# A change to a kernel

A Trainium2 kernel in Tile for eight cores. Each change is traced through the code before it is run; then its result is given, and at the end why.

## The inputs

From the reference program:

~~~python
kernel_name = 'mk_conv_preact_d1_conv_nhwc256_90a124'
_drawn_inputs = setup_float32
def setup_float32(seed: int = 0):
    np.random.seed(seed)
    _w = jnp.asarray
    def _rec_inputs():
        import jax
        import jax.numpy as jnp
        _gk = jax.random.key(0)
        x = -0.0003929 + 0.9999 * jax.random.normal(jax.random.fold_in(_gk, 1), (16, 64, 64, 256), jnp.float32)
        return x
    x = _rec_inputs()
    def _L0_conv_setup():
        import jax, jax.numpy as jnp
        import numpy as np
        B, H, W, C = (16, 64, 64, 256)
        key = jax.random.key(0)
        k1, k2, k3 = jax.random.split(key, 3)
        x = jax.random.normal(k1, (B, H, W, C), dtype=jnp.float32)
        W_qkv = jax.random.normal(k2, (C, 3 * C), dtype=jnp.float32) / np.sqrt(C)
        W_out = jax.random.normal(k3, (C, C), dtype=jnp.float32) / np.sqrt(C)
        b_out = jnp.zeros((C,), dtype=jnp.float32)
        return {'x': x, 'W_qkv': W_qkv, 'W_out': W_out, 'b_out': b_out}
    _L0_conv_all = _L0_conv_setup()
    _L0_conv_in = {k: v for k, v in _L0_conv_all.items() if k in ('W_qkv', 'W_out', 'b_out', )}
    del _L0_conv_all
    return {
        "x": x,
        "L0_conv_W_qkv": _L0_conv_in["W_qkv"],
        "L0_conv_W_out": _L0_conv_in["W_out"],
        "L0_conv_b_out": _L0_conv_in["b_out"],
    }
def setup_float32(seed=0):
    import zlib
    import numpy as np
    out = dict(_drawn_inputs(seed))
    spreads = {'L0_conv_b_out': (0.0, 0.1)}
    factors = {}
    for name, (base, spread) in spreads.items():
        noise = np.random.default_rng([zlib.crc32(name.encode()), seed]).standard_normal(out[name].shape)
        drawn = base * np.exp(spread * noise) if base else spread * noise
        out[name] = jnp.asarray(drawn.astype(out[name].dtype))
    for name, factor in factors.items():
        out[name] = (out[name] * factor).astype(out[name].dtype)
    return out
def setup_inputs():
    return {k: jnp.asarray(v).astype(jnp.bfloat16) for k, v in setup_float32(0).items()}
~~~

## The kernel

This version passes the check below.

~~~python
import re
import ml_dtypes
import numpy as np
from concourse import bass, mybir
from concourse.libnrt import PhysicalAddress, logical_to_physical_core_id
from concourse.replica_groups import get_dma_mask_from_physical
GROUPS = [list(range(8))]
WAVES = [4] * 8
LAND = 6
HALVES = 2
PIECES = tuple((i, i + 1) for i in range(7))
DEPTH = 4
BF = mybir.dt.bfloat16
F32 = mybir.dt.float32
ALU = mybir.AluOpType
ACTF = mybir.ActivationFunctionType
WARM = 15
LO, HI = 1e-20, 1e20
def _order():
    o = []
    text = """d0 warm tr00 tr01 x3 wa x3 sa0 s0 g0 tr10 x2 tr11 x3 d1 h100 bprep0 wb x2 w0 h101 b11 k00 sa1 k01 tr20 s1 g1 t00
        t01 send0 y0 d2 bprep1 w1 tr21 k10 bpreq0 b20 k11 b21 c00 c10 c20 ca0 t10 sa2 s2 g2 c30 t11 fh000 cb0 fh010 fh001
        send1 o000 bprep2 fh011 o001 f01 w2 z000 tr30 o010 k20 o011 z001 bpreq1 tr31 c01 c11 k21 h300 h301 c21 bpreq2 t20 h310 c31
        t21 send2 z010 z011 h311 sa3 ca1 cb1 f10 s3 g3 o10 f11 o11 tr40 bprep3 w3 c02 c12 z10 h400 tr41 h401"""
    last = len(WAVES) - 1
    for i in range(2, last + 1):
        p, n, q, u = i - 1, i + 1, i + 2, i + 3
        text += f" k{n}0" * (n <= last) + f" c0{i}" * (i > 2) + f" h{q}10 h{q}11 sa{q}" * (q <= last) + f" k{n}1" * (n <= last)
        text += f" c1{i}" * (i > 2) + " q" * (i == last) + f" s{q} g{q}" * (q <= last) + f" tr{u}0" * (u <= last)
        text += f" c2{i}" + f" bpreq{n} t{n}0" * (n <= last) + f" c3{i}" + f" t{n}1 send{n}" * (n <= last)
        text += f" h{u}00 h{u}01" * (u <= last) + f" z{p}1 ca{i} cb{i}" + f" bprep{q} w{q}" * (q <= last)
        text += f" f{i}0 o{i}0 f{i}1" + f" tr{u}1" * (u <= last) + f" o{i}1"
        text += f" z{i}0"
    text += f" v z{last}1 end"
    for s in text.split():
        m = re.fullmatch(r"(warm|end|wa|wb|sa|ca|cb|fh|send|bprep|bpreq|tr|c|[ktfodbxwhsgzyqvp])(\d*)", s)
        name, digits = m.groups()
        if name == "c":
            name, digits = "c" + digits[0], digits[1:]
        o.append((name, int(digits)) if name == "x" else (name, *(int(d) for d in digits)))
    return o
ORDER = _order()
def input_shard_spec():
    return {}
def _phys(arm, rank):
    chip0 = arm.logical - arm.logical % 8
    return logical_to_physical_core_id(chip0 + rank, arm.node_id_4, trn_type="TRN2")
def _fallback(tc, xrows, orows, *, ident, gmat, wqkv, wqT, wvo, wqs, bout, ones, ident2):
    nc = tc.nc
    X = mybir.AxisListType.X
    with (
        tc.sbuf_pool(name="fx", bufs=1) as fx,
        tc.sbuf_pool(name="fs", bufs=2) as fs,
        tc.psum_pool(name="fp", bufs=2) as fp,
        tc.psum_pool(name="fT", bufs=1) as fT,
        tc.For_i(0, 16, 1) as b,
    ):
        xt = fx.tile([128, 32, 258], BF, name="fxt")
        xT = fx.tile([128, 2, 4096], BF, name="fxT")
        kT = fx.tile([128, 2, 4096], F32, name="fkT")
        eT = fx.tile([128, 2, 4096], BF, name="feT")
        ex = fx.tile([128, 32, 256], BF, name="fex")
        res = fx.tile([128, 32, 256], BF, name="fres")
        nc.vector.memset(xt[:, :, 255:257], 1.0)
        nc.sync.dma_start(
            out=xt[:, :, 0:256], in_=xrows[bass.ds(b * 4096, 4096), :].rearrange("(p t) c -> p t c", t=32)
        )
        for j in range(32):
            ps = fp.tile([128, 2, 128], BF, name="fa")
            for cc in range(2):
                nc.tensor.transpose(ps[:, cc, :], xt[:, j, cc * 128 : (cc + 1) * 128], ident[:])
            nc.scalar.copy(xT[:, :, j * 128 : (j + 1) * 128], ps[:])
        bs = fs.tile([128, 2, 8, 6], F32, name="fbs")
        st = fs.tile([128, 2, 3], F32, name="fst")
        gst = fs.tile([128, 2, 3], F32, name="fgst")
        a = fs.tile([128, 2], F32, name="fa2")
        for cc in range(2):
            for h in range(8):
                nc.vector.bn_stats(bs[:, cc, h, :], xT[:, cc, h * 512 : (h + 1) * 512])
            nc.vector.bn_aggr(st[:, cc, 0:2], bs[:, cc, :, :].rearrange("p k s -> p (k s)"))
        nc.vector.tensor_tensor(st[:, :, 2], st[:, :, 0], st[:, :, 0], ALU.mult)
        ps = fp.tile([128, 2, 3], F32, name="fb")
        nc.tensor.matmul(
            ps[:].rearrange("p c s -> p (c s)"), lhsT=gmat[:], rhs=st[:].rearrange("p c s -> p (c s)"),
            start=True, stop=True,
        )
        nc.vector.tensor_copy(gst[:], ps[:])
        nc.vector.tensor_tensor(a[:], gst[:, :, 0], gst[:, :, 0], ALU.mult)
        nc.vector.tensor_tensor(a[:], gst[:, :, 2], a[:], ALU.subtract)
        nc.vector.tensor_tensor(a[:], gst[:, :, 1], a[:], ALU.add)
        nc.vector.tensor_scalar(a[:], a[:], 0.0, 1e-5, ALU.max, ALU.add)
        nc.scalar.activation(a[:], a[:], ACTF.Ln)
        nc.scalar.activation(a[:], a[:], ACTF.Exp, scale=-0.5)
        wk = fs.tile([128, 2, 256], BF, name="fwk")
        nm = fs.tile([128, 2], F32, name="fnm")
        mb = fs.tile([128, 2, 2], BF, name="fmb")
        bw = fs.tile([128, 2, 256], F32, name="fbw")
        nc.vector.tensor_scalar(nm[:], gst[:, :, 0], -1.0, None, ALU.mult)
        nc.vector.tensor_copy(mb[:, :, 0], gst[:, :, 0])
        nc.vector.tensor_scalar(mb[:, :, 1], mb[:, :, 0], -1.0, None, ALU.mult)
        for cc in range(2):
            nc.vector.tensor_scalar(wk[:, cc, :], wqkv[:, cc, 256:512], a[:, cc : cc + 1], None, ALU.mult)
            nc.vector.tensor_scalar(bw[:, cc, :], wqs[:], nm[:, cc : cc + 1], a[:, cc : cc + 1], ALU.mult, ALU.mult)
        mx = fs.tile([128, 2, 9], F32, name="fmx")
        for dc in range(2):
            for h in range(8):
                ps = fp.tile([128, 512], F32, name="fb")
                for cc in range(2):
                    nc.tensor.matmul(
                        ps[:], lhsT=wk[:, cc, dc * 128 : (dc + 1) * 128], rhs=xT[:, cc, h * 512 : (h + 1) * 512],
                        start=cc == 0, stop=cc == 1,
                    )
                nc.vector.tensor_copy(kT[:, dc, h * 512 : (h + 1) * 512], ps[:])
                nc.vector.reduce_max(mx[:, dc, h : h + 1], kT[:, dc, h * 512 : (h + 1) * 512], X)
            nc.vector.reduce_max(mx[:, dc, 8:9], mx[:, dc, 0:8], X)
            nc.vector.tensor_scalar(mx[:, dc, 8:9], mx[:, dc, 8:9], -1.0, None, ALU.mult)
            for h in range(8):
                nc.scalar.activation(
                    eT[:, dc, h * 512 : (h + 1) * 512], kT[:, dc, h * 512 : (h + 1) * 512], ACTF.Exp,
                    bias=mx[:, dc, 8:9],
                )
        for j in range(32):
            ps = fp.tile([128, 2, 128], BF, name="fa")
            for dc in range(2):
                nc.tensor.transpose(ps[:, dc, :], eT[:, dc, j * 128 : (j + 1) * 128], ident[:])
            nc.scalar.copy(ex[:, j, :].rearrange("p (d f) -> p d f", d=2), ps[:])
        rc = fs.tile([128, 2], F32, name="frc")
        tn = fs.tile([128, 2, 256], BF, name="ftn")
        for dc in range(2):
            T = fT.tile([128, 257], F32, name=f"fT{dc}")
            for j in range(32):
                nc.tensor.matmul(
                    T[:], lhsT=ex[:, j, dc * 128 : (dc + 1) * 128], rhs=xt[:, j, 0:257], start=j == 0, stop=j == 31
                )
            nc.vector.reciprocal(rc[:, dc : dc + 1], T[:, 256:257])
            nc.vector.tensor_scalar(tn[:, dc, :], T[:, 0:256], rc[:, dc : dc + 1], None, ALU.mult)
        rt = fs.tile([128, 2, 256], BF, name="frt")
        m2 = fs.tile([128, 2, 256], BF, name="fm2")
        bias = fs.tile([128, 256], F32, name="fbias")
        ps = fp.tile([128, 2, 256], F32, name="fb")
        for cc in range(2):
            for dc in range(2):
                nc.tensor.matmul(
                    ps[:, cc, :], lhsT=tn[:, dc, cc * 128 : (cc + 1) * 128], rhs=wqT[:, dc, :],
                    start=dc == 0, stop=dc == 1,
                )
        for cc in range(2):
            nc.vector.scalar_tensor_tensor(rt[:, cc, :], ps[:, cc, :], a[:, cc : cc + 1], bw[:, cc, :], ALU.mult, ALU.add)
        ps = fp.tile([128, 2, 256], F32, name="fb")
        for qc in range(2):
            for cc in range(2):
                nc.tensor.matmul(
                    ps[:, qc, :], lhsT=rt[:, cc, qc * 128 : (qc + 1) * 128], rhs=wvo[:, cc, :],
                    start=cc == 0, stop=cc == 1,
                )
        for qc in range(2):
            nc.vector.scalar_tensor_tensor(
                m2[:, qc, :], ps[:, qc, :], a[:, qc : qc + 1], ident2[:, qc, :], ALU.mult, ALU.add
            )
        ps = fp.tile([128, 256], F32, name="fb")
        nc.tensor.matmul(ps[:], lhsT=ones[0:1, 0:128], rhs=bout[:], start=True, stop=False)
        for i, rhs in ((0, ident2), (1, m2)):
            for qc in range(2):
                nc.tensor.matmul(
                    ps[:], lhsT=mb[:, qc, i : i + 1].to_broadcast([128, 128]), rhs=rhs[:, qc, :],
                    start=False, stop=i == 1 and qc == 1,
                )
        nc.scalar.copy(bias[:], ps[:])
        for j in range(32):
            ps = fp.tile([128, 256], F32, name="fb")
            for cc in range(2):
                nc.tensor.matmul(
                    ps[:], lhsT=xT[:, cc, j * 128 : (j + 1) * 128], rhs=m2[:, cc, :], start=cc == 0, stop=cc == 1
                )
            nc.vector.tensor_tensor(res[:, j, :], ps[:], bias[:], ALU.add)
        nc.sync.dma_start(
            out=orows[bass.ds(b * 4096, 4096), :].rearrange("(p t) c -> p t c", t=32), in_=res[:]
        )
def kernel(tc, ins, outs):
    nc = tc.nc
    x = ins["x"]
    out = outs[0]
    xrows = x.rearrange("b h w c -> (b h w) c")
    orows = out.rearrange("b h w c -> (b h w) c")
    pid = nc.sync.partition_id()
    gs = sorted({g for g in WAVES})
    ident_np = np.eye(128, dtype=np.float32).astype(ml_dtypes.bfloat16)
    g_np = np.kron(np.eye(16), np.ones((8, 8)) / 8.0).astype(np.float32)
    sel_np = np.zeros((8, 48, 4 * len(gs)), np.float32)
    for gi, g in enumerate(gs):
        for p in range(8):
            for r in range(8):
                if r // g == p // g:
                    for s in range(6):
                        sel_np[p, r * 6 + s, gi * 4 + s // 3 * 2 + min(s % 3, 1)] = 1.0 / g
    ident_d = nc.inline_tensor(ident_np, name="ident_c")
    g_d = nc.inline_tensor(g_np, name="gmat_c")
    sel_d = nc.inline_tensor(sel_np.reshape(8 * 48, 4 * len(gs)), name="sel_c")
    waves = []
    b0 = 0
    for g in WAVES:
        waves.append((g, b0, 4096 // g, 8 // g))
        b0 += 8 // g
    assert b0 == 16
    wave_first = []
    n = 0
    for g, b, n_w, nch in waves:
        wave_first.append(n)
        n += nch
    nw = len(waves)
    E = mybir.EngineType
    with tc.sbuf_pool(name="const", bufs=1) as cp:
        ident = cp.tile([128, 128], BF, name="ident")
        gmat = cp.tile([128, 128], F32, name="gmat")
        wqkv = cp.tile([128, 2, 768], BF, name="wqkv")
        wout = cp.tile([128, 2, 256], BF, name="wout")
        sel = cp.tile([48, 4 * len(gs)], F32, name="sel")
        bout = cp.tile([1, 256], BF, name="bout")
        ones = cp.tile([128, 512], BF, name="ones")
        ident2 = cp.tile([128, 2, 256], BF, name="ident2")
        wqT = cp.tile([128, 2, 256], BF, name="wqT")
        wvT = cp.tile([128, 2, 256], BF, name="wvT")
        wvo = cp.tile([128, 2, 256], BF, name="wvo")
        wqs = cp.tile([128, 256], F32, name="wqs")
        flag = cp.tile([1, 1], mybir.dt.int32, name="flag")
        with (
            tc.sbuf_pool(name="big", bufs=1) as bp,
            tc.sbuf_pool(name="xp", bufs=16) as xp,
            tc.sbuf_pool(name="xq", bufs=7) as xq,
            tc.sbuf_pool(name="wp", bufs=2) as wp,
            tc.sbuf_pool(name="ep", bufs=2) as ep,
            tc.sbuf_pool(name="op", bufs=4) as op,
            tc.psum_pool(name="pt", bufs=2) as pt,
            tc.psum_pool(name="pm", bufs=2) as pm,
            tc.psum_pool(name="pT", bufs=1) as pT,
        ):
            stl = [bp.tile([48, 128], F32, name=f"stl{w}") for w in range(nw)]
            tls = [
                bp.tile([128, g - 1, 2, 257], BF, name=f"tl{w}") if g > 1 else None
                for w, (g, b, n_w, nch) in enumerate(waves)
            ]
            lands = [bp.tile([128, 7, 1024], BF, name=f"land{i}") for i in range(LAND)]
            rland = bp.tile([128, 16], F32, name="rland")
            rall = bp.tile([128, 16], F32, name="rall")
            nc.gpsimd.memset(rland[:], 1.0)
            shared = [t[:] for t in (rland, *stl, *(t for t in tls if t is not None), *lands)]
            scratch = nc.dram_tensor("gate_scratch", [nw, 2], BF)
            xn, xT = [], []
            def load_chunk(w, k):
                g, b, n_w, nch = waves[w]
                t = xp.tile([128, 4, 258], BF, name="xn")
                nc.gpsimd.memset(t[:, :, 255:257], 1.0)
                src = xrows[bass.ds(pid * n_w + (b * 4096 + k * 512), 512), :]
                nc.sync.dma_start(out=t[:, :, 0:256], in_=src.rearrange("(p t) c -> p t c", t=4))
                xn.append(t)
            def load(i):
                if i == 0:
                    nc.scalar.dma_start(out=ident[:], in_=ident_d[:, :])
                    nc.scalar.dma_start(out=gmat[:], in_=g_d[:, :])
                    load_chunk(0, 0)
                    load_chunk(0, 1)
                    nc.sync.dma_start(out=wqkv[:], in_=ins["L0_conv_W_qkv"].rearrange("(c p) d -> p c d", p=128))
                    nc.sync.dma_start(out=sel[:], in_=sel_d[bass.ds(pid * 48, 48), :])
                    nc.sync.dma_start(out=wout[:], in_=ins["L0_conv_W_out"].rearrange("(c p) d -> p c d", p=128))
                    load_chunk(1, 0)
                    load_chunk(1, 1)
                    load_chunk(2, 0)
                    load_chunk(2, 1)
                    nc.sync.dma_start(out=bout[:], in_=ins["L0_conv_b_out"].rearrange("(o c) -> o c", o=1))
                    nc.gpsimd.memset(ident2[:], 0.0)
                    for c in range(2):
                        nc.gpsimd.tensor_copy(ident2[:, c, c * 128 : (c + 1) * 128], ident[:])
                else:
                    rest = [(w, k) for w in (range(3, 4) if i == 1 else range(4, nw)) for k in range(waves[w][3])]
                    for w, k in rest:
                        load_chunk(w, k)
            curT = []
            st_w = {}
            def new_T(first=False):
                T = [pT.tile([128, 512], F32, name=f"T{i}") for i in range(2)]
                if not first:
                    curT[:] = T
                    return T
                nc.tensor.matmul(
                    T[0][:, 257:512], lhsT=ones[:, 0:128], rhs=ones[:, 0:255], start=True, stop=True, skip_group_check=True
                )
                curT[:] = T
                return T
            def fill(n):
                for i in range(n):
                    nc.tensor.matmul(
                        curT[0][:, 257:512], lhsT=ones[:, 0:128], rhs=ones[:, 0:255], start=False, stop=True,
                        skip_group_check=True,
                    )
            def warm():
                nc.vector.memset(ones[:], 1.0)
                st_w[0] = {"T": new_T(True)}
                fill(WARM)
            def weights():
                for off, dst in ((0, wqT), (512, wvT)):
                    ps = pt.tile([128, 2, 256], BF, name="ptx")
                    for dc in range(2):
                        for cc in range(2):
                            nc.tensor.transpose(
                                ps[:, dc, cc * 128 : (cc + 1) * 128],
                                wqkv[:, cc, off + dc * 128 : off + (dc + 1) * 128],
                                ident[:],
                            )
                    nc.scalar.copy(dst[:], ps[:])
            def weights_b():
                ps = pt.tile([128, 2, 256], F32, name="ptx")
                for cc in range(2):
                    for ec in range(2):
                        nc.tensor.matmul(
                            ps[:, cc, :], lhsT=wvT[:, ec, cc * 128 : (cc + 1) * 128], rhs=wout[:, ec, :],
                            start=ec == 0, stop=ec == 1,
                        )
                nc.scalar.copy(wvo[:], ps[:])
                ps = pt.tile([128, 2, 256], F32, name="ptx")
                for dc in range(2):
                    nc.tensor.matmul(ps[:, 0, :], lhsT=ones[:, 0:128], rhs=wqT[:, dc, :], start=dc == 0, stop=dc == 1)
                nc.scalar.copy(wqs[:], ps[:, 0, :])
            bss = {}
            def tr(w, k):
                g, b, n_w, nch = waves[w]
                if k == 0:
                    bss[w] = wp.tile([128, 2, nch, 6], F32, name="bs")
                t = xn[wave_first[w] + k]
                tt = xq.tile([128, 2, 512], BF, name="xT")
                xT.append(tt)
                if w == 0:
                    for cc in range(2):
                        ps = pm.tile([128, 512], BF, name="mm") if k else pt.tile([128, 512], BF, name="ptx")
                        for j in range(4):
                            nc.tensor.transpose(
                                ps[:, j * 128 : (j + 1) * 128], t[:, j, cc * 128 : (cc + 1) * 128], ident[:]
                            )
                        nc.vector.bn_stats(bss[w][:, cc, k, :], ps[:])
                        nc.scalar.copy(tt[:, cc, :], ps[:])
                    return
                ps = pt.tile([128, 2, 512], BF, name="ptx")
                for j in range(4):
                    for cc in range(2):
                        nc.tensor.transpose(
                            ps[:, cc, j * 128 : (j + 1) * 128], t[:, j, cc * 128 : (cc + 1) * 128], ident[:]
                        )
                nc.scalar.copy(tt[:], ps[:])
            def bn_half(w, k, cc):
                nc.vector.bn_stats(bss[w][:, cc, k, :], xT[wave_first[w] + k][:, cc, :])
            def bn(w, k):
                tt = xT[wave_first[w] + k]
                for cc in range(2):
                    nc.vector.bn_stats(bss[w][:, cc, k, :], tt[:, cc, :])
            st_ps, st_x = {}, {}
            def stat_aggr(w):
                st = wp.tile([128, 2, 3], F32, name="st")
                for cc in range(2):
                    nc.vector.bn_aggr(st[:, cc, 0:2], bss[w][:, cc, :, :].rearrange("p k s -> p (k s)"))
                nc.vector.tensor_tensor(st[:, :, 2], st[:, :, 0], st[:, :, 0], ALU.mult)
                st_ps[w] = st
            def stat(w):
                st = st_ps[w]
                ps = curT[1][0:6, 260:388] if w not in (0, 2) else pm.tile([6, 128], F32, name="mm")
                nc.tensor.matmul(
                    ps[:], lhsT=st[:].rearrange("p c s -> p (c s)"), rhs=gmat[:], start=True, stop=True, skip_group_check=True
                )
                st_ps[w] = ps
            def stat_send(w):
                ps = st_ps[w]
                stx = wp.tile([6, 128], F32, name="stx")
                st_x[w] = stx
                nc.vector.tensor_copy(stx[:], ps[:])
                inc = cc_.remote_dma_broadcast_einops(
                    stl[w][:], stx[:], remote_sem=sem_st[w], repeat="R p f -> S (R p) f"
                )
                cc_.wait_inc(sem_st[w], inc, acquire=[stl[w][:]])
            def bprep(w):
                gi = gs.index(waves[w][0])
                ps = curT[1][:, 400:404].rearrange("p (c s) -> p c s", c=2) if w else pm.tile([128, 2, 2], F32, name="mm")
                nc.tensor.matmul(
                    ps[:].rearrange("p c s -> p (c s)"), lhsT=stl[w][:], rhs=sel[:, gi * 4 : gi * 4 + 4],
                    start=True, stop=True, skip_group_check=True,
                )
                gst = wp.tile([128, 2, 2], F32, name="gst")
                a = wp.tile([128, 2], F32, name="a")
                nc.vector.tensor_copy(gst[:], ps[:])
                nc.vector.tensor_tensor(a[:], gst[:, :, 0], gst[:, :, 0], ALU.mult)
                nc.vector.tensor_tensor(a[:], ps[:, :, 1], a[:], ALU.subtract)
                nc.vector.tensor_scalar(a[:], a[:], 0.0, 1e-5, ALU.max, ALU.add)
                nc.scalar.activation(a[:], a[:], ACTF.Ln)
                nc.scalar.activation(a[:], a[:], ACTF.Exp, scale=-0.5)
                st_w.setdefault(w, {}).update(gst=gst, a=a)
            def wscale(w):
                a = st_w[w]["a"]
                wk = wp.tile([128, 2, 256], BF, name="wk")
                for cc in range(2):
                    if w > 1:
                        nc.scalar.activation(wk[:, cc, :], wqkv[:, cc, 256:512], ACTF.Copy, scale=a[:, cc : cc + 1])
                    else:
                        nc.vector.tensor_scalar(wk[:, cc, :], wqkv[:, cc, 256:512], a[:, cc : cc + 1], None, ALU.mult)
                st_w[w]["wk"] = wk
            def bprep2(w):
                d = st_w[w]
                mb = wp.tile([128, 2, 2], BF, name="mb")
                bw = wp.tile([128, 2, 256], F32, name="bw")
                nm = wp.tile([128, 2], F32, name="nm")
                for cc in range(2):
                    nc.scalar.activation(nm[:, cc : cc + 1], d["gst"][:, cc, 0:1], ACTF.Copy, scale=d["a"][:, cc : cc + 1])
                nc.scalar.copy(mb[:, 0, :], d["gst"][:, :, 0])
                nc.scalar.activation(mb[:, 1, :], mb[:, 0, :], ACTF.Copy, scale=-1.0)
                for cc in range(2):
                    nc.scalar.activation(bw[:, cc, :], wqs[:], ACTF.Copy, scale=nm[:, cc : cc + 1])
                d.update(mb=mb, bw=bw)
            es = {}
            def kmm(w, k):
                tt, wk = xT[wave_first[w] + k], st_w[w]["wk"]
                kp = pm.tile([128, 4, 256], F32, name="mm")
                for j in range(4):
                    for cc in range(2):
                        nc.tensor.matmul(
                            kp[:, j, :], lhsT=tt[:, cc, j * 128 : (j + 1) * 128], rhs=wk[:, cc, :],
                            start=cc == 0, stop=cc == 1,
                        )
                e = ep.tile([128, 4, 256], BF, name="e")
                nc.scalar.activation(e[:], kp[:], ACTF.Exp)
                es[w, k] = e
            def tmm(w, k):
                nch = waves[w][3]
                if k == 0:
                    if w:
                        st_w[w]["T"] = new_T()
                T, e, t = st_w[w]["T"], es[w, k], xn[wave_first[w] + k]
                for j in range(4):
                    for dc in range(2):
                        nc.tensor.matmul(
                            T[dc][:, 0:257], lhsT=e[:, j, dc * 128 : (dc + 1) * 128], rhs=t[:, j, 0:257],
                            start=k == 0 and j == 0, stop=k == nch - 1 and j == 3,
                            skip_group_check=True,
                        )
            def done_T(w):
                cc_.wait_inc(
                    sem_lt[w], 16, acquire_for_writing=[st_w[w]["tx"][:]], block_collective=True
                )
            def tsend(w):
                g = waves[w][0]
                T, tl = st_w[w]["T"], tls[w]
                if g == 1:
                    return
                tx = wp.tile([128, 2, 257], BF, name="tx")
                nc.vector.tensor_copy(tx[:, 0, :], T[0][:, 0:257])
                nc.scalar.copy(tx[:, 1, :], T[1][:, 0:257])
                for arm in tc.SwitchCoreId([E.Pool], n=256):
                    r = arm.logical % 8
                    base = r - r % g
                    dsts, mask = [], 0xFFFF
                    for d in range(1, g):
                        ph = _phys(arm, base + ((r - base) ^ d))
                        pa = PhysicalAddress.from_phys(ph, node_id=arm.node_id_4)
                        mask &= get_dma_mask_from_physical(arm.pa.phys, ph)
                        dsts.append(bass.Dst(tl[:, d - 1, :, :], rid=pa.rid, pnc=pa.pnc, write_sem=sem_t[w].sem))
                    assert mask == 0xFFFF
                    cc_.remote_dma_fused(
                        [bass.RemoteDMATransfer(dma_engine_mask=mask, src=tx[:], dsts=dsts)], local_sem=sem_lt[w]
                    )
                    if w:
                        done_T(w - 1)
                cc_.wait_inc(sem_t[w], 16 * (g - 1), acquire=[tl[:]])
                st_w[w]["tx"] = tx
            def c0(w):
                d, tl = st_w[w], tls[w]
                dsum = wp.tile([128, 2, 1], F32, name="dsum")
                nc.vector.reduce_sum(
                    dsum[:, :, 0], tl[:, :, :, 256:257].rearrange("p i d o -> p d (i o)"), mybir.AxisListType.X
                )
                nc.vector.tensor_tensor(dsum[:], dsum[:], d["tx"][:, :, 256:257], ALU.add)
                nc.vector.reciprocal(rall[:, 2 * w : 2 * w + 2], dsum[:, :, 0])
            def c1(w):
                g = waves[w][0]
                d = st_w[w]
                tl = tls[w]
                rc = rall[:, 2 * w : 2 * w + 2]
                tn = wp.tile([128, 2, 256], BF, name="tn")
                d["tn"] = tn
                T = pt.tile([128, 2, 256], F32, name="ptx")
                for dc in range(2):
                    for i in range(g):
                        nc.tensor.matmul(
                            T[:, dc, :], lhsT=ident[:], rhs=d["tx"][:, dc, 0:256] if i == 0 else tl[:, i - 1, dc, 0:256],
                            start=i == 0, stop=i == g - 1,
                        )
                for dc in range(2):
                    nc.vector.tensor_scalar(tn[:, dc, :], T[:, dc, :], rc[:, dc : dc + 1], None, ALU.mult)
            def c2(w):
                d = st_w[w]
                ps = pt.tile([128, 2, 256], F32, name="ptx")
                rt = wp.tile([128, 2, 256], BF, name="rt")
                for cc in range(2):
                    for dc in range(2):
                        nc.tensor.matmul(
                            ps[:, cc, :], lhsT=d["tn"][:, dc, cc * 128 : (cc + 1) * 128], rhs=wqT[:, dc, :],
                            start=dc == 0, stop=dc == 1,
                        )
                for cc in range(2):
                    nc.vector.scalar_tensor_tensor(
                        rt[:, cc, :], ps[:, cc, :], d["a"][:, cc : cc + 1], d["bw"][:, cc, :], ALU.mult, ALU.subtract
                    )
                d["rt"] = rt
            def c3(w):
                d = st_w[w]
                ps = pt.tile([128, 2, 256], F32, name="ptx")
                for qc in range(2):
                    for cc in range(2):
                        nc.tensor.matmul(
                            ps[:, qc, :], lhsT=d["rt"][:, cc, qc * 128 : (qc + 1) * 128], rhs=wvo[:, cc, :],
                            start=cc == 0, stop=cc == 1,
                        )
                m2 = wp.tile([128, 2, 256], BF, name="m2")
                for qc in range(2):
                    nc.vector.scalar_tensor_tensor(
                        m2[:, qc, :], ps[:, qc, :], d["a"][:, qc : qc + 1], ident2[:, qc, :], ALU.mult, ALU.add
                    )
                d["m2"] = m2
            def c4a(w):
                d = st_w[w]
                mb = d["mb"]
                ps = pt.tile([128, 256], F32, name="ptx")
                nc.tensor.matmul(ps[:], lhsT=ones[0:1, 0:128], rhs=bout[:], start=True, stop=False)
                for qc in range(2):
                    nc.tensor.matmul(ps[:], lhsT=mb[:, 0, qc : qc + 1].to_broadcast([128, 128]), rhs=ident2[:, qc, :], start=False, stop=False)
                d["bp"] = ps
            def c4b(w):
                d = st_w[w]
                mb, m2, ps = d["mb"], d["m2"], d["bp"]
                for qc in range(2):
                    nc.tensor.matmul(ps[:], lhsT=mb[:, 1, qc : qc + 1].to_broadcast([128, 128]), rhs=m2[:, qc, :], start=False, stop=qc == 1)
                bias = wp.tile([128, 1, 256], F32, name="bias")
                nc.scalar.copy(bias[:, 0, :], ps[:])
                d["bias"] = bias
            def rsend():
                for arm in tc.SwitchCoreId([E.Pool], n=256):
                    r = arm.logical % 8
                    if r == 0:
                        cc_.wait_entry_barrier(synchronizes=[rland[:]])
                        cc_.wait_inc(sem_r, 8, acquire=[rland[:]])
                    elif r == 4:
                        root = _phys(arm, 0)
                        mask = get_dma_mask_from_physical(arm.pa.phys, root)
                        if mask == 0xFFFF:
                            mask = 0xAAAA
                        pa = PhysicalAddress.from_phys(root, node_id=arm.node_id_4)
                        cc_.remote_dma(
                            rland[:], rall[:], remote_sem=sem_r, pid=pa.pnc, routing_id=pa.rid, dma_engine_mask=mask,
                            local_sem=sem_lr,
                        )
            def verify():
                ok = bp.tile([128, 2, 16], F32, name="ok")
                oks = bp.tile([128, 1], F32, name="oks")
                onef = bp.tile([128, 1], F32, name="onef")
                nc.vector.memset(onef[:], 1.0)
                for i, t in enumerate((rall, rland)):
                    nc.vector.tensor_scalar(ok[:, i, :], t[:], HI, None, ALU.is_le)
                    nc.vector.scalar_tensor_tensor(ok[:, i, :], t[:], LO, ok[:, i, :], ALU.is_ge, ALU.mult)
                nc.vector.reduce_sum(oks[:], ok[:].rearrange("p i w -> p (i w)"), mybir.AxisListType.X)
                ps = pt.tile([1, 1], F32, name="ptx")
                nc.tensor.matmul(ps[:], lhsT=oks[:], rhs=onef[:], start=True, stop=True)
                nc.vector.tensor_scalar(flag[:], ps[:], 4095.5, None, ALU.is_lt)
                st_w["flag"] = nc.values_load(flag[0:1, 0:1], min_val=0, max_val=1)
            fps = {}
            mines = []
            def parts(i):
                return 2 if i < HALVES else 1
            def done_o(i):
                cc_.wait_inc(sem_lo[i], 8 * parts(i), acquire_for_writing=[mines[i][:]], block_collective=True)
            def end():
                for arm in tc.SwitchCoreId([E.Pool], n=256):
                    done_T(nw - 1)
                    if arm.logical % 8 == 4:
                        cc_.wait_inc(sem_lr, 8, acquire_for_writing=[rall[:]], block_collective=True)
                    if arm.logical % 8:
                        done_o(14)
                        done_o(15)
            def fin(w, k):
                g, b, n_w, nch = waves[w]
                d = st_w[w]
                tt = xT[wave_first[w] + k]
                fp = pm.tile([128, 4, 256], F32, name="mm")
                for j in range(4):
                    for cc in range(2):
                        nc.tensor.matmul(
                            fp[:, j, :], lhsT=tt[:, cc, j * 128 : (j + 1) * 128], rhs=d["m2"][:, cc, :],
                            start=cc == 0, stop=cc == 1,
                        )
                fps[w, k] = fp
            def fin_half(w, cc, h):
                tt = xT[wave_first[w]]
                if cc == 0:
                    fps[w, 0, h] = pm.tile([128, 2, 256], F32, name="mm")
                for j in (2 * h, 2 * h + 1):
                    nc.tensor.matmul(
                        fps[w, 0, h][:, j % 2, :], lhsT=tt[:, cc, j * 128 : (j + 1) * 128], rhs=st_w[w]["m2"][:, cc, :],
                        start=cc == 0 and j % 2 == 0, stop=cc == 1, skip_group_check=True,
                    )
            def out_chunk(w, k, h=0):
                i = wave_first[w] + k
                nh = parts(i)
                if h == 0:
                    mines.append(op.tile([128, 1024], BF, name="mine"))
                mine, land = mines[i], lands[i % LAND]
                fp = fps[w, k, h][:] if (w, k, h) in fps else fps[w, k][:, h * 4 // nh : (h + 1) * 4 // nh, :]
                n = 1024 // nh
                cols = slice(h * n, (h + 1) * n)
                nc.vector.tensor_tensor(
                    mine[:, cols].rearrange("p (t c) -> p t c", c=256), fp,
                    st_w[w]["bias"][:].to_broadcast([128, 4 // nh, 256]), ALU.add,
                )
                s = sem_o[i] if h == 0 else sem_p[i]
                if i >= LAND:
                    up = cc_.remote_sem_update_broadcast(sem_f[i - LAND], release=[land[:]])
                    cc_.wait_inc(
                        sem_f[i - LAND], up.ins.remote_sem_inc(), acquire_for_writing=[land[:]], block_collective=True
                    )
                for arm in tc.SwitchCoreId([E.Pool], n=256):
                    r = arm.logical % 8
                    if r == 0:
                        cc_.wait_entry_barrier(synchronizes=[land[:, :, cols]])
                        cc_.wait_inc(s, 7 * 8, acquire=[land[:, :, cols]])
                        continue
                    root = _phys(arm, 0)
                    mask = get_dma_mask_from_physical(arm.pa.phys, root)
                    if mask == 0xFFFF:
                        mask = 0x5555 if r % 2 else 0xAAAA
                    pa = PhysicalAddress.from_phys(root, node_id=arm.node_id_4)
                    cc_.remote_dma(
                        land[:, r - 1, cols], mine[:, cols], remote_sem=s, pid=pa.pnc, routing_id=pa.rid,
                        dma_engine_mask=mask, local_sem=sem_lo[i],
                    )
                    if i >= 2:
                        done_o(i - 2)
                if h == nh - 1:
                    with tc.If(pid == 0):
                        paced(
                            nc.sync.dma_start(
                                out=region(w, k)[:, 0:1, :], in_=mine[:].rearrange("p (o f) -> p o f", o=1)
                            )
                        )
            def region(w, k):
                g, b, n_w, nch = waves[w]
                return orows[b * 4096 : b * 4096 + 8 * n_w, :].rearrange(
                    "(r k p t) c -> k p r (t c)", r=8, k=nch, p=128, t=4
                )[k]
            def gate(w):
                nc.sync.dma_start(out=scratch[w : w + 1, :], in_=st_w[w]["tx"][0:1, 0, 0:2])
            stores = []
            def paced(store):
                if len(stores) >= DEPTH:
                    tc.add_manual_dep(
                        store.ins, stores[-DEPTH],
                        mybir.DependencyInfo(mybir.DependencyClass.Sync, mybir.DependencyReason.DATA),
                        reason="bounded store queue",
                    )
                stores.append(store.ins.name)
            def store_land(w, k, h=0):
                i = wave_first[w] + k
                n = 1024 // parts(i)
                cols = slice(h * n, (h + 1) * n)
                with tc.If(pid == 0):
                    for p0, p1 in PIECES[:: parts(i)]:
                        p1 = min(p0 + parts(i), 7)
                        paced(
                            nc.sync.dma_start(
                                out=region(w, k)[:, p0 + 1 : p1 + 1, cols], in_=lands[i % LAND][:, p0:p1, cols]
                            )
                        )
            nc.scalar.preload_act_table_set("natural_log_exp_and_others")
            n_f = 16 - LAND
            with (
                tc.collective(replica_groups=GROUPS, shared_outs=shared, sems=3 * nw + 34 + n_f + 7) as cc_,
                tc.manual_schedule(engines={E.PE, E.DVE, E.Activation, E.Pool, E.SP}),
            ):
                sem_st = cc_.sems[0:nw]
                sem_t = cc_.sems[nw : 2 * nw]
                sem_o = cc_.sems[2 * nw : 2 * nw + 16]
                sem_f = cc_.sems[2 * nw + 16 : 2 * nw + 16 + n_f]
                sem_lo = cc_.sems[2 * nw + 16 + n_f : 2 * nw + 32 + n_f]
                sem_lt = cc_.sems[2 * nw + 32 + n_f : 3 * nw + 32 + n_f]
                sem_r, sem_lr, *sem_p = cc_.sems[3 * nw + 32 + n_f :]
                for name, *args in ORDER:
                    {"d": load, "warm": warm, "tr": tr, "b": bn, "x": fill, "w": wscale, "sa": stat_aggr, "s": stat, "g": stat_send, "wa": weights, "wb": weights_b, "h": bn_half, "bprep": bprep, "bpreq": bprep2,
                     "k": kmm, "t": tmm, "send": tsend, "c0": c0, "c1": c1, "c2": c2, "c3": c3, "ca": c4a, "cb": c4b, "fh": fin_half, "f": fin,
                     "o": out_chunk, "z": store_land, "y": gate, "end": end, "q": rsend, "v": verify}[name](*args)
        with tc.If(st_w["flag"] != 0):
            _fallback(
                tc, xrows, orows, ident=ident, gmat=gmat, wqkv=wqkv, wqT=wqT, wvo=wvo, wqs=wqs, bout=bout, ones=ones,
                ident2=ident2,
            )
~~~

## The check

Each version is built for the chip and then run in the instruction-level simulator with its race detector on. The run must end, and the outputs must be finite and agree with the reference within bounds. A version can fail by a data race, a semaphore race, a deadlock, NaN or inf, wrong values, a read of memory that it has not written, or a refusal by the build. The simulator fills memory that was never written with NaN and refuses most reads of bytes that still belong to an earlier tile. Tile gives a tile its slot at its first write; tiles of one tag take their slots in the order in which the code first writes them, while other ready work may be reordered; a deadlock over slots is found when the kernel is built.

## Change 1, to the kernel above

~~~diff
--- before.py
+++ after.py
@@ -7,7 +7,7 @@
 GROUPS = [list(range(8))]
 WAVES = [4] * 8
 LAND = 6
-HALVES = 2
+HALVES = 5
 PIECES = tuple((i, i + 1) for i in range(7))
 DEPTH = 4
 BF = mybir.dt.bfloat16
@@ -37,7 +37,13 @@
         name, digits = m.groups()
         if name == "c":
             name, digits = "c" + digits[0], digits[1:]
-        o.append((name, int(digits)) if name == "x" else (name, *(int(d) for d in digits)))
+        args = tuple(int(d) for d in digits)
+        if name == "x":
+            args = (int(digits),)
+        if name in ("o", "z") and len(args) == 2 and 2 * args[0] + args[1] < HALVES:
+            o += [(name, *args, 0), (name, *args, 1)]
+        else:
+            o.append((name, *args))
     return o
 ORDER = _order()
 def input_shard_spec():
~~~

### Trace

1. The diff, hunk by hunk.
 - `HALVES = 2` becomes 5. `parts(i)` now returns 2 for chunks 0 to 4. This touches `sem_o`, `sem_p`, `sem_lo`, the column slices of `mine` and `lands`, and the piece step in `store_land`.
 - `_order()` now builds `args`. A two-digit `o` or `z` with `2 * args[0] + args[1] < HALVES` is emitted twice, with h=0 and h=1.

2. Does the parser produce the right calls? All `WAVES` are 4, so nch = 8 // 4 = 2 and `wave_first[w]` = 2w, which matches the parser's `2 * args[0] + args[1]`. Tokens `o000 o001 o010 o011` and `z000`… have three digits and stay as they were. `o10`, `o11`, `o20` (i = 2, 3, 4) split, and so do `z10`, `z11`, `z20`. `o21` gives 5, which is not below 5, so it stays whole. The `x` branch still passes a single integer. Closed.

3. Do the `sem_p` indices fit? The collective has 3*8 + 34 + 10 + 7 = 75 semaphores. The tail begins at 24 + 32 + 10 = 66 and holds 9: `sem_r`, `sem_lr` and seven in `sem_p`. The highest index used is `sem_p[4]`. Closed by the unpacking line.

4. Shapes for i=2, h=1: nh = 2, n = 512, cols = 512:1024. The key (1,0,1) is not in `fps`, so `fps[1,0][:, 2:4, :]` is read, which is [128,2,256]. The bias broadcast is [128,2,256] and the output view of `mine` is [128,2,256]. `f10` writes all four rows before either half. `mines.append` runs at h=0 only, so `mines[2]` is the same tile for both halves. The operands of the added VectorE add are one PSUM tensor and one SBUF tensor, as the Trainium skill's limit of one PSUM tensor input for a VectorE instruction allows.

5. Landing and stores. Core 0 waits 56 on `sem_o[2]` for the first half and 56 on `sem_p[2]` for the second: seven senders at 8 each, one semaphore per half. `store_land` takes `PIECES[::2]`, giving p0 = 0, 2, 4, 6 and p1 = 2, 4, 6, 7, so all seven rows go out per half. Core 0's own store runs once, at h == nh - 1. Buffer reuse `if i >= LAND` begins at i=6, where h is only 0, so `sem_f` is not signalled twice. The reuse token follows the z calls for both halves of the older chunk. Closed.

6. Local completion, counted by semaphore. Each nonroot core calls `remote_dma(... local_sem=sem_lo[i])` once per half, 8 each. `done_o(i)` waits `8 * parts(i)`, so for chunks 0 to 4 one wait of 16 covers both halves. The totals agree if `done_o` is called once per chunk.

7. Is it called once? The lines `if i >= 2:` / `done_o(i - 2)` stand in the arm loop with no test on h. Before the change, split chunks were 0 and 1 and never entered this branch. Now:
 - i=2, h=0: `done_o(0)`, wait 16 on `sem_lo[0]`; h=1: `done_o(0)` again, another 16.
 - i=3: `done_o(1)` twice.
 - i=4: `done_o(2)` twice.
 - i=5: `done_o(3)` once; i=15: `done_o(13)` once; `end` does 14 and 15.
 Increments on `sem_lo[0]` are only chunk 0's two sends, 16 in total, and no later chunk names that semaphore.

8. Does the second wait pass on the old value? The call is `wait_inc(sem, amount)`, fed elsewhere by `inc` returned from a broadcast and by `up.ins.remote_sem_inc()`: an amount of increments to consume, not an absolute level. Under that reading the second call needs a total of 32 on `sem_lo[0]` and only 16 ever come. The body of `wait_inc` is not printed, and no semaphore in the passing code is waited on twice, so an absolute threshold is not excluded by the lines. Names and arguments favour the increment reading.

9. Consequence under that reading. On cores 1 to 7 the Pool arm of chunk 2, h=1 issues its send and then waits for ever. It never reaches the following Pool work, such as the send for chunk 3. Core 0 then waits on 56 for `sem_o[3]`, which never fills. `block_collective=True` holds later collective work too. No other core raises a local `sem_lo[0]`, so nothing releases it.

10. Remaining places. The `op` pool has 4 slots; `mines[4]` takes `mines[0]`'s slot after the first `done_o(0)`, so early overwriting is not the problem. PSUM and SBUF sizes are unchanged. The paced store chain gains core-0 stores, each depending on the store four back, always earlier in the list, so no cycle arises there.

11. Weighing. Indices, shapes and landing counts close. The one fault is the repeated `done_o(i - 2)` for i = 2, 3, 4, met first at chunk 2's second half on every nonroot core and on every schedule. The forecast is a hang, with doubt only over the unprinted semantics of `wait_inc`.

Verdict before the run: it deadlocks (chance of passing: 15 in 100).

### Result

The version deadlocked.

~~~text
concourse.bass_interp.DeadlockException: Deadlock detected!
 Core 6 deadlocked waiting for Sem177 (DVE_88), sem=102 is_ge 209 in instruction I-15618
 Core 6 deadlocked waiting for Sem143 (collective_42_88), sem=16 is_ge 32 in instruction I-20829
~~~

## Trying a fix

Step 7 found it: `done_o(i - 2)` runs for both halves of chunk 2. `collective_42` is `sem_lo[0]`, since its slice starts at 2*8 + 16 + 10 = 42; its two sends give 16, while the repeated wait raises the target to 32. The `DVE_88` line is likely a consequence.

~~~diff
--- before.py
+++ after.py
@@ -641,5 +641,5 @@
                         dma_engine_mask=mask, local_sem=sem_lo[i],
                     )
-                    if i >= 2:
+                    if i >= 2 and h == 0:
                         done_o(i - 2)
                 if h == nh - 1:
~~~

Each chunk's local count is now announced once: 16 for chunks 0 to 4, 8 for the rest, equal to the sends. The wait stays before `mines[4]` reuses the slot of `mines[0]`. Landing counts and the reuse signals, which begin at chunk 6, are unaffected by the halves. A second fault could hide in the longer paced store chain, but its dependences all point backwards, so a pass is likely. Chance of passing: 88 in 100.

The patched version passed the check.

The pass confirms that the repeated announcement was the fault. It does not separately test the reading of the DVE line, and the patched version was not run on a chip. The patch cures the fault and keeps all five split chunks. The wait still follows the first half's send, as it did in change 1, so it holds the second half's send of chunks 2 to 4. The test `h == nh - 1` would place it after both.

## Why change 1 failed

Counts announced with `wait_inc` add up, so the total announced on a semaphore must not exceed what its senders raise; this is settled from the tools' source. In the passing kernel `HALVES = 2` protected these lines: the split chunks 0 and 1 never passed the test `if i >= 2:`. The program's own count is wrong, so a chip would hang too (not run); the Trainium skill's page on hangs lists unsatisfiable semaphore waits as a cause.

The trace in hindsight. The forecast of a hang was right. Step 7 decided it by listing the calls. Step 8 left `wait_inc` open because its body is not printed; the run settles that it counts increments.

Step 9's "Core 0 then waits on 56 for `sem_o[3]`" is wrong as an engine wait at that point: that `wait_inc` has no `block_collective`, so it holds core 0's later accesses to the acquired slice, such as its store, and the end of the kernel.

Step 10's "after the first `done_o(0)`" is false: both announcements precede the first write of `mines[4]`, so that write waits for their sum, which never comes.

The semaphore counts of step 3 (75, tail of 9) and the 16 per split chunk of step 6 recount correctly.

To carry over. When a change makes a send routine run more than once per chunk, check every wait announcement in its body, and compare the total announced on each semaphore with the increments that its senders make.
